# A change to a kernel

A Trainium2 kernel in Tile for eight cores. Each change is traced through the code before it is run; then its result is given, and at the end why.

## The inputs

From the reference program:

~~~python
kernel_name = 'mk_conv_preact_d2_conv_nchw384_d61436'
def setup_float32(seed: int = 0):
    np.random.seed(seed)
    _w = jnp.asarray
    def _rec_inputs():
        import jax
        import jax.numpy as jnp
        _gk = jax.random.key(0)
        x = -0.0003483 + 1 * jax.random.normal(jax.random.fold_in(_gk, 1), (1, 384, 192, 192), jnp.float32)
        return x
    x = _rec_inputs()
    def _L0_conv_setup():
        import jax, jax.numpy as jnp
        import numpy as np
        from jax import lax
        DIM = 384
        HEADS = 8
        DS = 2
        def _topk_softmax(attn, kk):
            idx = lax.top_k(attn, kk)[1]
            mask = jax.nn.one_hot(idx, attn.shape[-1], dtype=attn.dtype).sum(-2)
            return jax.nn.softmax(jnp.where(mask > 0, attn, -jnp.inf), axis=-1)
        key = jax.random.key(0)
        ks = jax.random.split(key, 6)
        d = DIM
        x = jax.random.normal(ks[0], (1, d, 192, 192), jnp.float32)
        w_qkv = jax.random.normal(ks[1], (3 * d, d), jnp.float32) * 0.02
        b_qkv = jnp.zeros((3 * d,), jnp.float32)
        w_dw = jax.random.normal(ks[2], (3 * d, 1, 3, 3), jnp.float32) * 0.1
        b_dw = jnp.zeros((3 * d,), jnp.float32)
        w_proj = jax.random.normal(ks[3], (d, d), jnp.float32) * 0.02
        b_proj = jnp.zeros((d,), jnp.float32)
        temperature = jnp.ones((HEADS, 1, 1), jnp.float32)
        a1 = jnp.array([0.2], jnp.float32)
        a2 = jnp.array([0.2], jnp.float32)
        a3 = jnp.array([0.2], jnp.float32)
        a4 = jnp.array([0.2], jnp.float32)
        return {'x': x, 'w_qkv': w_qkv, 'b_qkv': b_qkv, 'w_dw': w_dw, 'b_dw': b_dw, 'w_proj': w_proj, 'b_proj': b_proj, 'temperature': temperature, 'a1': a1, 'a2': a2, 'a3': a3, 'a4': a4}
    _L0_conv_all = _L0_conv_setup()
    _L0_conv_in = {k: v for k, v in _L0_conv_all.items() if k in ('w_qkv', 'b_qkv', 'w_dw', 'b_dw', 'w_proj', 'b_proj', 'temperature', 'a1', 'a2', 'a3', 'a4', )}
    del _L0_conv_all
    def _L1_conv_setup():
        import jax, jax.numpy as jnp
        import numpy as np
        STRIDE = 1
        PAD = 3
        def _dwconv(x, w, stride, pad):
            C = x.shape[1]
            return jax.lax.conv_general_dilated(x, w, window_strides=(stride, stride), padding=[(pad, pad), (pad, pad)], dimension_numbers=('NCHW', 'OIHW', 'NCHW'), feature_group_count=C)
        key = jax.random.key(0)
        k1, k2 = jax.random.split(key)
        x = jax.random.normal(k1, (16, 384, 64, 64), dtype=jnp.float32)
        k_sz = 7
        fan_out = 1 * k_sz * k_sz
        std = np.sqrt(2.0 / fan_out).astype(np.float32)
        weight = jax.random.normal(k2, (384, 1, k_sz, k_sz), dtype=jnp.float32) * std
        return {'x': x, 'weight': weight}
    _L1_conv_all = _L1_conv_setup()
    _L1_conv_in = {k: v for k, v in _L1_conv_all.items() if k in ('weight', )}
    del _L1_conv_all
    return {
        "x": x,
        "L0_conv_w_qkv": _L0_conv_in["w_qkv"],
        "L0_conv_b_qkv": _L0_conv_in["b_qkv"],
        "L0_conv_w_dw": _L0_conv_in["w_dw"],
        "L0_conv_b_dw": _L0_conv_in["b_dw"],
        "L0_conv_w_proj": _L0_conv_in["w_proj"],
        "L0_conv_b_proj": _L0_conv_in["b_proj"],
        "L0_conv_temperature": _L0_conv_in["temperature"],
        "L0_conv_a1": _L0_conv_in["a1"],
        "L0_conv_a2": _L0_conv_in["a2"],
        "L0_conv_a3": _L0_conv_in["a3"],
        "L0_conv_a4": _L0_conv_in["a4"],
        "L1_conv_weight": _L1_conv_in["weight"],
    }
def setup_inputs():
    return {k: jnp.asarray(v).astype(jnp.bfloat16) for k, v in setup_float32(0).items()}
~~~

## The kernel

This version passes the check below. Lines that stand in the diff are not repeated here, as marked.

~~~python
import numpy as np
import ml_dtypes
import concourse.bass as bass
from concourse import mybir
from concourse.libnrt import ArmIdentity, get_dma_mask_from_physical
from concourse.kernels.custom_comms.mesh import tile_mesh_allgather_device, tile_mesh_alltoall_device
BF = mybir.dt.bfloat16
F32 = mybir.dt.float32
ALU = mybir.AluOpType
ACTF = mybir.ActivationFunctionType
AX = mybir.AxisListType
GROUPS = [list(range(8))]
NPX = 12 * 192 * 192
KS = (24, 32, 36, 38)
SEGS = ((0, 1, 2), (2, 3, 4, 5), (5, 6, 7))
BLKS = ((0, 1, 2), (1, 2, 3, 4), (3, 4, 5))
SOFF = (0, 3, 7)
BOFF = (0, 192, 448)
def input_shard_spec():
    return {"L1_conv_weight": (("core_a", "core_b", "hbm"), None, None, None)}
class Pack:
    def __init__(self):
        self.parts, self.n = {}, 0
    def add(self, name, a):
        a = np.asarray(a, np.float64)
        p, shape = a.shape[0], a.shape[1:]
        w = int(np.prod(shape))
        self.parts[name] = (p, shape, self.n, a.reshape(p, w))
        self.n += w
    def array(self, dt):
        out = np.zeros((128, self.n))
        for p, _, o, a in self.parts.values():
            out[:p, o:o + a.shape[1]] = a
        return np.ascontiguousarray(out).astype(dt)
    def view(self, tile, name):
        p, shape, o, a = self.parts[name]
        v = tile[0:p, o:o + a.shape[1]]
        if len(shape) == 2:
            v = v.rearrange("p (a b) -> p a b", a=shape[0])
        return v
def kernel(tc, ins, outs):
    nc = tc.nc
    pid = nc.partition_id()
    x = ins["x"][:, :, :, :].rearrange("o c h w -> (o c) h w")
    xk = x.rearrange("(k p) h w -> p k h w", p=128)
    ch = np.arange(384)
    ind = np.zeros((128, 3, 32)); indT = np.zeros((32, 3, 128))
    ind[ch % 128, ch // 128, ch // 12] = 1
    indT[ch // 12, ch // 128, ch % 128] = 1
    perm = np.zeros((49, 49))
    idx = np.arange(49).reshape(7, 7)
    for k in range(4):
        for o_, i_ in zip(idx.ravel(), np.rot90(idx, k).ravel()):
            perm[i_, o_] += 0.25
    segm = np.zeros((128, 10)); oh48 = np.zeros((128, 3, 48)); same = np.zeros((128, 7, 128)); hsel = np.zeros((8, 3, 128))
    pairs = [(a, t) for t in range(3) for a in range(3) if set(SEGS[a]) & set(SEGS[t])]
    for t in range(3):
        for p in range(128):
            c = 128 * t + p
            segm[p, SOFF[t] + SEGS[t].index(c // 48)] = 1
            oh48[p, t, c % 48] = 1
            hsel[c // 48, t, p] = 1
    for i, (a, t) in enumerate(pairs):
        same[:, i, :] = ((128 * a + np.arange(128))[:, None] // 48) == ((128 * t + np.arange(128))[None, :] // 48)
    hmask = np.ones((104, 2)); hmask[0:4, 0] = 0; hmask[100:104, 1] = 0
    upw = np.zeros((96, 192)); upw[np.arange(192) // 2, np.arange(192)] = 1
    CB = Pack()
    CB.add("eye", np.eye(128)); CB.add("ind", ind); CB.add("perm", perm); CB.add("upw", upw); CB.add("eye64", np.concatenate([np.eye(64), np.eye(64)]))
    CE = Pack()
    CE.add("ind", ind); CE.add("indT", indT); CE.add("hsel", hsel)
    CF = Pack()
    CF.add("segm", segm); CF.add("oh48", oh48)
    CF.add("hmask", hmask); CF.add("eye", np.eye(128)); CF.add("same", same)
    edge = np.ones((8, 2)); edge[0, 0] = 0; edge[7, 1] = 0
    t_cb = nc.inline_tensor(CB.array(ml_dtypes.bfloat16), name="c_bf")
    t_cf = nc.inline_tensor(CF.array(np.float32), name="c_f32")
    t_ce = nc.inline_tensor(CE.array(np.float32), name="c_early")
    t_edge = nc.inline_tensor(edge.astype(np.float32), name="c_edge")
    AW = 207 * 7
    Ad = nc.dram_tensor("Ad", [48, AW], BF)
    Td = nc.dram_tensor("Td", [104, 48, 728], BF)
    NCH = 8
    CC = 48 // NCH
    Od = nc.dram_tensor("Od", [48, 192, 192], BF)
    Ld = nc.dram_tensor("Ld", [8, 48, 192 * 192], BF)
    const = tc.sbuf_pool(name="const", bufs=1)
# ... lines 87 to 92 stand in the diff
    xs_ = cp.tile([128, 3, 28, 192], BF, name="xs_", tag="xs")
    wqkv_n = s1.tile([128, 12, 384], BF, name="wqkv_n", tag="qT")
    wp_n = wqkv_n[:, 9:12]
    w7 = cp.tile([48, 49], BF, name="w7")
    edg = cp.tile([128, 2], F32, name="edg")
    b_q = cp.tile([128, 9], BF, name="b_q")
    b_d = cp.tile([128, 18], BF, name="b_d")
    dw = cp.tile([128, 9, 9], BF, name="dw")
    b_pj = cp.tile([1, 384], BF, name="b_pj")
    tmp8 = cp.tile([8, 1], BF, name="tmp8")
    a_b = cp.tile([128, 4], BF, name="a_b")
    wq = ins["L0_conv_w_qkv"][:, :].rearrange("(t p) c -> p t c", p=128)
    with nc.allow_non_contiguous_dma(reason="small"):
        nc.scalar.dma_start(out=cb[:], in_=t_cb[:, :])
        nc.scalar.dma_start(out=dw[:], in_=ins["L0_conv_w_dw"][:, :, :, :].rearrange("(t p) a i j -> p t (a i j)", p=128))
        for k in range(3):
            nc.sync.dma_start(out=xs_[:, k, 2:26, :], in_=xk[:, k, bass.ds(pid * 24, 24), :])
        nc.scalar.dma_start(out=w7[:], in_=ins["L1_conv_weight"][:, :, :, :].rearrange("c a i j -> c (a i j)"))
        nc.sync.dma_start(out=wqkv_n[:, 0:9], in_=wq[:, :])
        nc.scalar.dma_start(out=ce[:], in_=t_ce[:, :])
        nc.sync.dma_start(out=xs_[:, :, 0:2, :], in_=xk[:, :, bass.ds((pid * 24 + 190) % 192, 2), :])
        nc.sync.dma_start(out=xs_[:, :, 26:28, :], in_=xk[:, :, bass.ds((pid * 24 + 24) % 192, 2), :])
        nc.sync.dma_start(out=wp_n, in_=ins["L0_conv_w_proj"][:, :].rearrange("(t p) c -> p t c", p=128))
        nc.gpsimd.dma_start(out=b_q[:], in_=ins["L0_conv_b_qkv"][:].rearrange("(t p) -> p t", p=128))
        for j in range(2):
            nc.gpsimd.dma_start(out=b_d[64 * j:64 * j + 64], in_=ins["L0_conv_b_dw"][:].rearrange("(t p) -> p t", p=64))
        nc.gpsimd.dma_start(out=edg[:], in_=t_edge[:, :][bass.ds(pid, 1), :].broadcast_to([128, 2]))
        nc.sync.dma_start(out=cf[:], in_=t_cf[:, :])
        nc.sync.dma_start(out=b_pj[:], in_=ins["L0_conv_b_proj"][:].rearrange("(o c) -> o c", o=1))
        nc.sync.dma_start(out=tmp8[:], in_=ins["L0_conv_temperature"][:, :, :].rearrange("h a b -> h (a b)"))
        for i in range(4):
            nc.sync.dma_start(out=a_b[:, i:i + 1], in_=ins[f"L0_conv_a{i+1}"][:].rearrange("(o a) -> o a", o=1).broadcast_to([128, 1]))
    ey, indb, perm_t, upw_t, ey64 = (CB.view(cb, n) for n in ("eye", "ind", "perm", "upw", "eye64"))
    ind32, indTt, hsel_t = (CE.view(ce, n) for n in ("ind", "indT", "hsel"))
    segm_t, oh_t, hm, ey32, same_t = (CF.view(cf, n) for n in ("segm", "oh48", "hmask", "eye", "same"))
    ones32 = cp.tile([128, 1], F32, name="ones32")
    onesb = cp.tile([128, 104], BF, name="onesb")
    mhalf = cp.tile([128, 8], F32, name="mhalf")
    nc.vector.memset(ones32[:], 1.0)
    nc.vector.memset(onesb[:], 1.0)
    nc.vector.memset(mhalf[:], -0.5)
    psp_c = tc.psum_pool(name="psp", bufs=2)
    psp = psp_c.__enter__()
    def bankA(dt=F32):
# ... lines 137 to 158 stand in the diff
    pt = bankB(BF)
    nc.tensor.transpose(pt[0:49, 0, 0:48], w7[:], ey[0:48, 0:48])
    w7T = cp.tile([49, 48], BF, name="w7T")
# ... lines 162 to 180 stand in the diff
    for k in range(3):
        for i in range(36):
            nc.tensor.matmul(ps1[:, 0, 0:32], xc[:, k, 128 * i:128 * i + 128], indb[:, k, :], start=(n == 0), stop=(n == 107))
            n += 1
    sq = cp.tile([128, 3, 2], F32, name="sq")
    junk = cp.tile([128, 4608], BF, name="junk", tag="Z")
    for k in range(3):
        nc.scalar.activation(out=junk[:, 0:2688], in_=xc[:, k, 0:2688], func=ACTF.Square, accum_out=sq[:, k, 0:1])
        nc.vector.scalar_tensor_tensor(out=junk[:, 2688:4608], in0=xc[:, k, 2688:4608], scalar=1.0, in1=xc[:, k, 2688:4608],
                                       op0=ALU.mult, op1=ALU.mult, accum_out=sq[:, k, 1:2])
    sm1 = cp.tile([128, 32], F32, name="sm1")
    nc.vector.tensor_copy(out=sm1[:], in_=ps1[:, 0, 0:32])
    pst = bankB()
    nc.tensor.matmul(pst[0:32, 0, 0:1], sm1[:], ones32[:], start=True, stop=True)
    for k in range(3):
        nc.tensor.matmul(pst[0:32, 0, 2:4], ind32[:, k, :], sq[:, k, :], start=(k == 0), stop=(k == 2))
    st1 = cp.tile([32, 2], F32, name="st1")
    nc.vector.tensor_copy(out=st1[:, 0:1], in_=pst[0:32, 0, 0:1])
# ... lines 199 to 204 stand in the diff
        nc.vector.tensor_scalar(out=m2[:], in0=sums, scalar1=1.0 / NPX, scalar2=None, op0=ALU.mult)
        nc.vector.tensor_copy(out=mr[:, 0], in_=m2[:, 0])
        nc.vector.tensor_tensor(out=m2[:, 0], in0=m2[:, 0], in1=m2[:, 0], op=ALU.mult)
        nc.vector.scalar_tensor_tensor(out=m2[:, 1], in0=m2[:, 1], scalar=1e-5, in1=m2[:, 0], op0=ALU.add, op1=ALU.subtract)
        nc.gpsimd.tensor_tensor(out=mr[:, 1], in0=m2[:, 1], in1=mhalf[0:npart, 0:ng], op=ALU.pow)
        return mr
    s1s = cp.tile([32, 2], F32, name="s1s")
    nc.vector.tensor_reduce(out=s1s[:], in_=st1g[:].rearrange("p r f -> p f r"), axis=AX.X, op=ALU.add)
    mr1 = mean_rstd(s1s[:].unsqueeze(2), 32, 1, "mr1")
    pch = bankB()
# ... lines 215 to 221 stand in the diff
    mhl = cp.tile([128, 3, 2], BF, name="mhl")
    nc.vector.tensor_copy(out=mhl[:, :, 0], in_=chn[:, :, 0])
    nc.vector.tensor_tensor(out=mhl[:, :, 1], in0=chn[:, :, 0], in1=mhl[:, :, 0], op=ALU.subtract)
    pbi = bankB()
    for t in range(9):
        for k in range(3):
            nc.tensor.matmul(pbi[:, 0, 2 * t:2 * t + 2], wT[:, k, 128 * t:128 * t + 128], mhl[:, k, :], start=(k == 0), stop=(k == 2))
# ... lines 229 to 266 stand in the diff
    evp = evc.__enter__()
    def pads(tt):
# ... lines 269 to 275 stand in the diff
                for i in range(2):
                    rr = 4 * u + 2 * i
                    nc.tensor.matmul(pq[:, i, 0:384], wT[:, k, 128 * t:128 * t + 128], xs_[:, k, rr:rr + 2, :].rearrange("p h w -> p (h w)"),
                                     start=(k == 0), stop=(k == 2))
            ev = evp.tile([128, 2, 2, 192], BF, name="ev")
            nc.scalar.activation(out=ev[:].rearrange("p a b w -> p a (b w)"), in_=pq[:, :, 0:384], func=ACTF.Identity, bias=bias[:, t:t + 1])
# ... lines 282 to 287 stand in the diff
        ps = [bankB(), bankB()]
        for tap in range(9):
            di, dj = tap // 3, tap % 3
            for q in range(2):
                for i in range(2):
                    for j in range(2):
                        r0 = 6 * j + 3 * q + di
                        nc.tensor.matmul(ps[i][64 * j:64 * j + 64, q, 0:288], dg[64 * i:64 * i + 64, 9 * t + tap, :],
                                         src[64 * i:64 * i + 64, r0:r0 + 3, dj:dj + 96], start=(tap == 0), stop=(tap == 8))
# ... lines 297 to 319 stand in the diff
    for t in range(3):
        k0, kn = 384 + 48 * SEGS[t][0], 48 * len(SEGS[t])
        for n in range(12):
            nc.tensor.matmul(psS[:, 0, so:so + kn], qf[:, n, 128 * t:128 * t + 128], qf[:, n, k0:k0 + kn], start=(n == 0), stop=(n == 11))
        so += kn
    for a in range(2):
        for t in range(3):
            c0 = 384 * a + 128 * t
            for n in range(12):
                nc.tensor.matmul(psG[:, a, 128 * t:128 * t + 128], qf[:, n, c0:c0 + 128], qf[:, n, c0:c0 + 128], start=(n == 0), stop=(n == 11))
    pay = s1.tile([128, 150], F32, name="pay")
    sg = s1.tile([128, 10, 48], F32, name="sg", tag="sgb")
    nc.vector.tensor_tensor(out=sg[:], in0=psS[:, 0, 0:480].rearrange("p (s d) -> p s d", d=48), in1=segm_t.unsqueeze(2).broadcast_to([128, 10, 48]), op=ALU.mult)
    for t in range(3):
        nc.vector.tensor_reduce(out=pay[:, 48 * t:48 * t + 48], in_=sg[:, SOFF[t]:SOFF[t] + len(SEGS[t])].rearrange("p s d -> p d s"), axis=AX.X, op=ALU.add)
    gd = s1.tile([128, 2, 3, 128], F32, name="gd", tag="gda")
    for a in range(2):
        nc.vector.tensor_tensor(out=gd[:, a], in0=psG[:, a, 0:384].rearrange("p (t c) -> p t c", t=3), in1=ey32.unsqueeze(1).broadcast_to([128, 3, 128]), op=ALU.mult)
# ... lines 338 to 417 stand in the diff
    pt = bankB(BF)
    for i in range(10):
        nc.tensor.transpose(pt[:, i // 7, 128 * (i % 7):128 * (i % 7) + 128], bdp[:, i].rearrange("p a c -> p (a c)"), ey)
    nc.vector.tensor_copy(out=AT[:, 0:7].rearrange("p b c -> p (b c)"), in_=pt[:, 0, 0:896])
    nc.scalar.copy(out=AT[:, 7:10].rearrange("p b c -> p (b c)"), in_=pt[:, 1, 0:384])
    g = s1.tile([128, 3, 2, 576], BF, name="g", tag="pool")
    PT = s1.tile([96, 8, 12, 48], BF, name="PT", tag="qT")
    tP = xsT
    psm = psp.tile([128, 2, 512], F32, name="pa", tag="pa")
    for q in range(2):
        for t in range(3):
            ps = bankB()
            nb = len(BLKS[t])
            for bi, B in enumerate(BLKS[t]):
                for j in range(2):
                    nc.tensor.matmul(ps[:, j, 0:288], AT[64 * j:64 * j + 64, BOFF[t] // 64 + bi, :], vd[64 * j:64 * j + 64, B, 288 * q:288 * q + 288],
                                     start=(bi == 0), stop=(bi == nb - 1))
            nc.scalar.activation(out=g[:, t, :, 288 * q:288 * q + 288], in_=ps[:, :, 0:288], func=ACTF.Gelu)
    n = 0
    for q in range(2):
        for j in range(2):
            for i in range(3):
                r = 6 * j + 3 * q + i
                if n % 2 == 0:
                    ps = bankB()
                o_ = ps[0:96, n % 2, 0:384]
                nc.tensor.matmul(o_, onesb[0:1, 0:96], b_pj[:], start=True, stop=False)
                for t in range(3):
                    nc.tensor.matmul(o_, g[:, t, j, 96 * (3 * q + i):96 * (3 * q + i) + 96], wpT[:, t, :], start=False, stop=(t == 2))
                nc.scalar.copy(out=PT[:, :, r, :], in_=o_.rearrange("p (s c) -> p s c", s=8))
                n += 1
            rs = slice(6 * j + 3 * q, 6 * j + 3 * q + 3)
            nc.vector.tensor_tensor(out=tP[:, :, rs], in0=PT[:, :, rs], in1=xsT[:, :, rs], op=ALU.add)
            nc.vector.tensor_tensor(out=tP[:, :, rs], in0=tP[:, :, rs], in1=PT[:, :, rs], op=ALU.mult)
    for r in range(12):
        for f, src in ((0, PT), (1, tP)):
            nc.tensor.matmul(psm[0:104, f, 0:384], onesb[0:96, :], src[:, :, r, :], start=(r == 0), stop=(r == 11))
    p1r = bankB()
    for f in range(2):
        nc.tensor.matmul(p1r[0:104, 0, 32 * f:32 * f + 32], st1[:, f:f + 1].broadcast_to([32, 104]), ey32[0:32, 0:32], start=True, stop=True)
    st1r = cp.tile([104, 2, 32], F32, name="st1r")
    nc.vector.tensor_copy(out=st1r[:].rearrange("p f g -> p (f g)"), in_=p1r[0:104, 0, 0:64])
    st2a = cp.tile([104, 2, 32], F32, name="st2a")
    for f in range(2):
        nc.vector.tensor_reduce(out=st2a[:, f], in_=psm[0:104, f, 0:384].rearrange("p (g c) -> p g c", c=12), axis=AX.X, op=ALU.add)
    st2 = cp.tile([104, 8, 8], F32, name="st2")
    for f in range(2):
        nc.vector.scalar_tensor_tensor(out=st2[:, :, 4 * f:4 * f + 4], in0=st2a[:, f].rearrange("p (s g) -> p s g", g=4), scalar=4.0,
                                       in1=st1r[:, f].rearrange("p (s g) -> p s g", g=4), op0=ALU.mult, op1=ALU.add)
    PTr = cp.tile([96, 100, 48], BF, name="PTr", tag="Z")
    nc.gpsimd.memset(PTr[:, 0:2], 0.0)
    nc.gpsimd.memset(PTr[:, 98:100], 0.0)
    tile_mesh_alltoall_device(tc, PTr[:, 2:98].rearrange("p (r l) c -> p r (l c)", r=8), PT[:].rearrange("p s r c -> p s (r c)"), replica_groups=GROUPS)
    st2g = cp.tile([104, 8, 8], F32, name="st2g")
    tile_mesh_alltoall_device(tc, st2g[:], st2[:], replica_groups=GROUPS)
    s2s = cp.tile([104, 8], F32, name="s2s")
    nc.vector.tensor_reduce(out=s2s[:], in_=st2g[:].rearrange("p r f -> p f r"), axis=AX.X, op=ALU.add)
    mr2 = mean_rstd(s2s[:].rearrange("p (f g) -> p f g", f=2), 104, 4, "mr2")
# ... lines 476 to 481 stand in the diff
    psp_c = tc.psum_pool(name="psp2", bufs=2)
    psp = psp_c.__enter__()
    s2c = tc.sbuf_pool(name="s2", bufs=3)
    s2 = s2c.__enter__()
    odv = Od[:, :, :].rearrange("c (b p) w -> b p c w", b=2)
    ov = outs[0][:, :, :, :].rearrange("o c h w -> (o c) (h w)")
    ovr = outs[0][:, :, :, :].rearrange("o c (b p) w -> b p (o c) w", b=2)
    def arms(engine):
        for arm in tc.SwitchCoreId([engine], n=128):
            r = arm.logical % 8
            tgt = next(a for a in (ArmIdentity(k, n=128) for k in range(128)) if a.logical == arm.logical - r)
            yield arm, r, tgt
    with tc.collective(replica_groups=GROUPS, shared_outs=[Ld[:, :, :]], sems=NCH) as cc:
        for q in range(NCH):
            c0 = CC * q
            PD = s2.tile([96, 100, 2, CC], BF, name="PD")
            (nc.vector.tensor_copy if q == 0 else nc.scalar.copy)(out=PD[:], in_=PTr[:, :, c0:c0 + CC].unsqueeze(2).broadcast_to([96, 100, 2, CC]))
            PDf = PD[:].rearrange("p l d c -> p (l d) c")
            for (a, z) in ((c0, c0 + 4), (c0 + 4, c0 + 6)) if (c0 % 12) == 0 else ((c0, c0 + 2), (c0 + 2, c0 + 6)):
                gq = a // 12
                for b in range(2):
                    pu = bankA()
                    for c in range(a, z):
                        lr0 = 48 * b
                        nc.tensor.matmul(pu[0:104, (c - a) // 2, 192 * ((c - a) % 2):192 * ((c - a) % 2) + 192],
                                         PDf[:, 2 * lr0:2 * lr0 + 104, c - c0], upw_t, start=True, stop=True)
                    nb = (z - a) // 2
                    xv = xr[:, a:z, b, 4:196].rearrange("p (n e) w -> p n e w", e=2)
                    nc.vector.scalar_tensor_tensor(out=xv, in0=xv, scalar=nm[:, b, gq:gq + 1], in1=pu[0:104, 0:nb, 0:384].rearrange("p n (e w) -> p n e w", e=2),
                                                   op0=ALU.subtract, op1=ALU.add)
            o = s2.tile([104, CC, 2, 192], BF, name="o")
            for c in range(c0, c0 + CC):
                gq = c // 12
                T = T1 if c < 24 else T2
                pc = psp.tile([128, 2, 512], F32, name="pb", tag="pb")
                pv = pc[0:104, 0, 0:384].rearrange("p (b w) -> p b w", b=2)
                for dj in range(7):
                    nc.tensor.matmul(pv, T[:, c % 24, :, dj], xr[:, c, :, 1 + dj:193 + dj], start=(dj == 0), stop=(dj == 6))
                tt = s2.tile([104, 2, 192], BF, name="tt")
                nc.scalar.activation(out=tt[:], in_=pv, func=ACTF.Identity, bias=mr2[:, 0, gq:gq + 1], scale=mr2[:, 1, gq:gq + 1])
                nc.vector.tensor_tensor(out=o[:, c - c0], in0=tt[:], in1=xr[:, c, :, 4:196], op=ALU.add)
            for arm, r, tgt in arms(mybir.EngineType.SP):
                for b in range(2):
                    if r:
                        nc.sync.dma_start(out=odv[b][:, c0:c0 + CC, :], in_=o[4:100, :, b, :])
                    else:
                        nc.sync.dma_start(out=ovr[b][:, c0:c0 + CC, :], in_=o[4:100, :, b, :])
            for arm, r, tgt in arms(mybir.EngineType.Pool):
                if r:
                    mask = get_dma_mask_from_physical(int(arm) % 128, int(tgt) % 128)
                    src = Od[c0:c0 + CC, :, :].rearrange("c h w -> c (h w)")
                    cc.remote_dma(Ld[r, c0:c0 + CC, :], src, remote_sem=cc.sems[q], pid=tgt.pa.pnc, routing_id=tgt.pa.rid, dma_engine_mask=mask)
                else:
                    if q == 0:
                        cc.wait_entry_barrier(synchronizes=[Ld[:, :, :]])
                    cc.wait_inc(cc.sems[q], 80, acquire=[Ld[1:8, c0:c0 + CC, :]])
            for arm, r, tgt in arms(mybir.EngineType.SP):
                if r == 0:
                    nc.sync.dma_start(out=ov.rearrange("(r c) f -> r c f", r=8)[1:8, c0:c0 + CC], in_=Ld[1:8, c0:c0 + CC, :])
    for z in (s2c, psp_c, const):
        z.__exit__(None, None, None)
~~~

## The check

Each version is built for the chip and then run in the instruction-level simulator with its race detector on. The run must end, and the outputs must be finite and agree with the reference within bounds. A version can fail by a data race, a semaphore race, a deadlock, NaN or inf, wrong values, a read of memory that it has not written, or a refusal by the build. The simulator fills memory that was never written with NaN and refuses most reads of bytes that still belong to an earlier tile. Tile gives a tile its slot at its first write; tiles of one tag take their slots in the order in which the code first writes them, while other ready work may be reordered; a deadlock over slots is found when the kernel is built. The race detector takes semaphore waits and drains, with what follows from them, as order. Queue order serves between TensorE's matmuls and transposes, except in the row-tile case below; on another engine it does not order a compute instruction's write after an earlier compute instruction's read, whatever the distance. It also counts as data races, when nothing orders them, two engines on one PSUM bank and 32-partition quadrant, reads included; two matmuls from different row tiles of one tiling mode into one bank and quadrant; and two Pool instructions in which different Q7 cores both read or both write the same 16 partitions, the cores being counted from each operand's start partition. A wait on an engine's compute instruction covers its earlier compute instructions. Most reads of SBUF or PSUM bytes last written under another tensor's name are refused, padding included.

## Change 1, to the kernel above

~~~diff
--- before.py
+++ after.py
@@ -87,6 +87,9 @@
     cp = const.__enter__()
     s1c = tc.sbuf_pool(name="s1", bufs=1)
     s1 = s1c.__enter__()
+    ET = mybir.EngineType
+    msc = tc.manual_schedule(engines={ET.PE, ET.DVE, ET.Activation, ET.Pool, ET.SP})
+    msc.__enter__()
     cb = cp.tile([128, CB.n], BF, name="cb")
     cf = cp.tile([128, CF.n], F32, name="cf")
     ce = s1.tile([128, CE.n], F32, name="ce", tag="pool")
@@ -137,22 +140,6 @@
         return psp.tile([128, 2, 512] if dt == F32 else [128, 2, 1024], dt, name="pa", tag="pa")
     def bankB(dt=F32):
         return psp.tile([128, 2, 512] if dt == F32 else [128, 2, 1024], dt, name="pb", tag="pb")
-    wT = cp.tile([128, 3, 1152], BF, name="wT")
-    for k in range(3):
-        pt = bankB(BF)
-        for t in range(9):
-            nc.tensor.transpose(pt[:, t // 8, 128 * (t % 8):128 * (t % 8) + 128], wqkv_n[:, t, 128 * k:128 * k + 128], ey)
-        nc.scalar.copy(out=wT[:, k, 0:1024], in_=pt[:, 0, :])
-        nc.scalar.copy(out=wT[:, k, 1024:1152], in_=pt[:, 1, 0:128])
-    wpT = cp.tile([128, 3, 384], BF, name="wpT")
-    pt = bankB(BF)
-    for k in range(3):
-        for t in range(3):
-            c0 = 384 * k + 128 * t
-            nc.tensor.transpose(pt[:, c0 // 1024, c0 % 1024:c0 % 1024 + 128], wp_n[:, t, 128 * k:128 * k + 128], ey)
-    wpf = wpT[:].rearrange("p k o -> p (k o)")
-    nc.vector.tensor_copy(out=wpf[:, 0:1024], in_=pt[:, 0, :])
-    nc.vector.tensor_copy(out=wpf[:, 1024:1152], in_=pt[:, 1, 0:128])
     dg = cp.tile([128, 81, 64], BF, name="dg")
     nc.gpsimd.tensor_tensor(out=dg[:], in0=ey64.unsqueeze(1).broadcast_to([128, 81, 64]),
                             in1=dw[:].rearrange("p t f -> p (t f)").unsqueeze(2).broadcast_to([128, 81, 64]), op=ALU.mult)
@@ -162,19 +149,12 @@
     nc.vector.tensor_copy(out=w7T[:], in_=pt[0:49, 0, 0:48])
     p7 = bankB()
     nc.tensor.matmul(p7[0:48, 0, 0:49], w7T[:], perm_t, start=True, stop=True)
-    Asb = cp.tile([48, 207, 7], BF, name="Asb", tag="Z")
+    Asb = s1.tile([48, 207, 7], BF, name="Asb", tag="xsT")
     nc.vector.memset(Asb[:], 0.0)
     for d in range(7):
         nc.vector.tensor_copy(out=Asb[:, 103 + 3 - d, :], in_=p7[0:48, 0, 7 * d:7 * d + 7])
     nc.sync.dma_start(out=Ad[:, :], in_=Asb[:].rearrange("c u d -> c (u d)"))
     Adh = Ad[:, :].tensor
-    ptp = bankB()
-    tm8 = cp.tile([8, 1], F32, name="tm8")
-    nc.vector.tensor_copy(out=tm8[:], in_=tmp8[:])
-    for t in range(3):
-        nc.tensor.matmul(ptp[:, 0, t:t + 1], hsel_t[:, t, :], tm8[:], start=True, stop=True)
-    tmp_c = cp.tile([128, 3], F32, name="tmp_c")
-    nc.vector.tensor_copy(out=tmp_c[:], in_=ptp[:, 0, 0:3])
     xc = xs_[:, :, 2:26, :].rearrange("p k h w -> p k (h w)")
     ps1 = bankA()
     n = 0
@@ -199,6 +179,16 @@
     nc.vector.tensor_reduce(out=st1[:, 1:2], in_=pst[0:32, 0, 2:4], axis=AX.X, op=ALU.add)
     st1g = cp.tile([32, 8, 2], F32, name="st1g")
     tile_mesh_allgather_device(tc, st1g[:], st1[:], "R p f -> S p R f", replica_groups=GROUPS)
+    wT = cp.tile([128, 3, 1152], BF, name="wT")
+    for k in range(3):
+        pt = bankB(BF)
+        for t in range(9):
+            nc.tensor.transpose(pt[:, t // 8, 128 * (t % 8):128 * (t % 8) + 128], wqkv_n[:, t, 128 * k:128 * k + 128], ey)
+        nc.scalar.copy(out=wT[:, k, 0:1024], in_=pt[:, 0, :])
+        nc.scalar.copy(out=wT[:, k, 1024:1152], in_=pt[:, 1, 0:128])
+    xs2v = s1.tile([128, 3, 12, 192], BF, name="xs2v", tag="qT")
+    xs2 = cp.tile([128, 3, 12, 96], BF, name="xs2", tag="Z")
+    nc.vector.tensor_tensor(out=xs2v[:], in0=xs_[:, :, 2:26:2, :], in1=xs_[:, :, 3:26:2, :], op=ALU.add)
     def mean_rstd(sums, npart, ng, name):
         mr = cp.tile([npart, 2, ng], F32, name=name)
         m2 = cp.tile([npart, 2, ng], F32, name=name + "t")
@@ -215,7 +205,7 @@
     for k in range(3):
         nc.tensor.matmul(pch[:, 0, 2 * k:2 * k + 2], indTt[:, k, :], mr1[:].rearrange("p f o -> p (f o)"), start=True, stop=True)
     chn = cp.tile([128, 3, 2], F32, name="chn")
-    nc.vector.tensor_copy(out=chn[:].rearrange("p k f -> p (k f)"), in_=pch[:, 0, 0:6])
+    ag1_done = nc.vector.tensor_copy(out=chn[:].rearrange("p k f -> p (k f)"), in_=pch[:, 0, 0:6])
     for (a, z) in ((0, 128), (128, 1152)):
         for k in range(3):
             nc.vector.tensor_scalar(out=wT[:, k, a:z], in0=wT[:, k, a:z], scalar1=chn[:, k, 1:2], scalar2=None, op0=ALU.mult)
@@ -229,38 +219,34 @@
     bias = cp.tile([128, 9], F32, name="bias")
     nc.vector.tensor_reduce(out=bias[:], in_=pbi[:, 0, 0:18].rearrange("p (t f) -> p t f", f=2), axis=AX.X, op=ALU.add)
     nc.vector.tensor_tensor(out=bias[:], in0=b_q[:], in1=bias[:], op=ALU.subtract)
+    ptp = bankB()
+    tm8 = cp.tile([8, 1], F32, name="tm8")
+    nc.vector.tensor_copy(out=tm8[:], in_=tmp8[:])
+    for t in range(3):
+        nc.tensor.matmul(ptp[:, 0, t:t + 1], hsel_t[:, t, :], tm8[:], start=True, stop=True)
+    tmp_c = cp.tile([128, 3], F32, name="tmp_c")
+    nc.vector.tensor_copy(out=tmp_c[:], in_=ptp[:, 0, 0:3])
     bd32 = cp.tile([128, 18], F32, name="bd32")
     nc.vector.tensor_copy(out=bd32[:], in_=b_d[:])
-    xs2v = s1.tile([128, 3, 12, 192], BF, name="xs2v", tag="qT")
-    xs2 = cp.tile([128, 3, 12, 96], BF, name="xs2", tag="Z")
-    nc.vector.tensor_tensor(out=xs2v[:], in0=xs_[:, :, 2:26:2, :], in1=xs_[:, :, 3:26:2, :], op=ALU.add)
-    nc.vector.tensor_tensor(out=xs2[:], in0=xs2v[:, :, :, 0::2], in1=xs2v[:, :, :, 1::2], op=ALU.add)
-    xsT = s1.tile([96, 8, 12, 48], BF, name="xsT")
-    for r0 in range(0, 12, 4):
-        pt = bankA(BF)
-        for r in range(4):
-            for k in range(3):
-                c0 = 512 * (r % 2) + 128 * k
-                nc.tensor.transpose(pt[0:96, r // 2, c0:c0 + 128], xs2[:, k, r0 + r, :], ey)
-        for r in range(4):
-            nc.scalar.mul(out=xsT[:, :, r0 + r, :], in_=pt[0:96, r // 2, 512 * (r % 2):512 * (r % 2) + 384].rearrange("p (s c) -> p s c", s=8), mul=0.5)
+    xh = x.rearrange("c h w -> h c w")
+    first_bg = [True]
+    def gate(d):
+        if first_bg[0]:
+            tc.add_manual_dep(d.ins, ag1_done.ins.name, mybir.DependencyInfo(mybir.DependencyClass.Sync, mybir.DependencyReason.DATA), reason="background loads after the first exchange")
+            first_bg[0] = False
     xr = cp.tile([104, 48, 2, 200], BF, name="xr")
-    nc.vector.memset(xr[:, :, :, 0:4], 0.0)
-    nc.vector.memset(xr[:, :, :, 196:200], 0.0)
-    nc.vector.memset(xr[0:4, :, 0, 4:196], 0.0)
-    nc.vector.memset(xr[96:104, :, 1, 4:196], 0.0)
-    xh = x.rearrange("c h w -> h c w")
+    T1 = cp.tile([104, 24, 104, 7], BF, name="T1")
+    for q in range(16):
+        src = bass.AP(Adh, 3 * q * AW + 103 * 7, [[AW, 3], [-7, 104], [1, 728]])
+        d = nc.sync.dma_start(out=Td[:, 3 * q:3 * q + 3, :].rearrange("p c f -> c p f"), in_=src)
+        gate(d)
+    def load_T(T, half):
+        for q in range(4):
+            nc.sync.dma_start(out=T[:, 6 * q:6 * q + 6].rearrange("p c m d -> p c (m d)"), in_=Td[:, 24 * half + 6 * q:24 * half + 6 * q + 6, :])
     for q in range(8):
         cs = slice(6 * q, 6 * q + 6)
         nc.sync.dma_start(out=xr[4:104, cs, 0, 4:196], in_=xh[0:100, bass.ds(pid * 48 + 6 * q, 6), :])
         nc.sync.dma_start(out=xr[0:100, cs, 1, 4:196], in_=xh[92:192, bass.ds(pid * 48 + 6 * q, 6), :])
-    T1 = cp.tile([104, 24, 104, 7], BF, name="T1")
-    for q in range(16):
-        src = bass.AP(Adh, 3 * q * AW + 103 * 7, [[AW, 3], [-7, 104], [1, 728]])
-        nc.sync.dma_start(out=Td[:, 3 * q:3 * q + 3, :].rearrange("p c f -> c p f"), in_=src)
-    def load_T(T, half):
-        for q in range(4):
-            nc.sync.dma_start(out=T[:, 6 * q:6 * q + 6].rearrange("p c m d -> p c (m d)"), in_=Td[:, 24 * half + 6 * q:24 * half + 6 * q + 6, :])
     load_T(T1, 0)
     qkp = s1.tile([128, 6, 14, 98], BF, name="qkp", tag="pool")
     evc = tc.sbuf_pool(name="ev", bufs=2)
@@ -269,7 +255,7 @@
         nc.vector.memset(tt[:, :, :, 0:1], 0.0)
         nc.vector.memset(tt[:, :, :, 97:98], 0.0)
     pads(qkp)
-    def qkv_tile(t, dst):
+    def qkv_tile(t, dst, hook=None):
         for u in range(7):
             pq = bankA()
             for k in range(3):
@@ -282,6 +268,8 @@
             vm = evp.tile([128, 2, 192], BF, name="vm")
             nc.vector.tensor_tensor(out=vm[:], in0=ev[:, :, 0, :], in1=ev[:, :, 1, :], op=ALU.max)
             nc.vector.tensor_tensor(out=dst[:, 2 * u:2 * u + 2, 1:97], in0=vm[:, :, 0::2], in1=vm[:, :, 1::2], op=ALU.max)
+            if hook:
+                hook()
         nc.vector.tensor_scalar(out=dst[:, 0, 1:97], in0=dst[:, 0, 1:97], scalar1=edg[:, 0:1], scalar2=None, op0=ALU.mult)
         nc.vector.tensor_scalar(out=dst[:, 13, 1:97], in0=dst[:, 13, 1:97], scalar1=edg[:, 1:2], scalar2=None, op0=ALU.mult)
     def dw_tile(t, src, out, o0):
@@ -297,23 +285,47 @@
         for i in range(2):
             nc.scalar.activation(out=out[:, o0 + i].rearrange("p (q f) -> p q f", q=2), in_=ps[i][:, :, 0:288], func=ACTF.Identity,
                                  bias=bd32[:, 2 * t + i:2 * t + i + 1])
-    for t in range(6):
+    qkv_tile(0, qkp[:, 0])
+    wpT = cp.tile([128, 3, 384], BF, name="wpT")
+    pt = bankB(BF)
+    for k in range(3):
+        for t in range(3):
+            c0 = 384 * k + 128 * t
+            nc.tensor.transpose(pt[:, c0 // 1024, c0 % 1024:c0 % 1024 + 128], wp_n[:, t, 128 * k:128 * k + 128], ey)
+    wpf = wpT[:].rearrange("p k o -> p (k o)")
+    nc.vector.tensor_copy(out=wpf[:, 0:1024], in_=pt[:, 0, :])
+    nc.vector.tensor_copy(out=wpf[:, 1024:1152], in_=pt[:, 1, 0:128])
+    nc.vector.tensor_tensor(out=xs2[:], in0=xs2v[:, :, :, 0::2], in1=xs2v[:, :, :, 1::2], op=ALU.add)
+    xsT = s1.tile([96, 8, 12, 48], BF, name="xsT", tag="xsT")
+    for r0 in range(0, 12, 4):
+        pt = bankA(BF)
+        for r in range(4):
+            for k in range(3):
+                c0 = 512 * (r % 2) + 128 * k
+                nc.tensor.transpose(pt[0:96, r // 2, c0:c0 + 128], xs2[:, k, r0 + r, :], ey)
+        for r in range(4):
+            nc.scalar.mul(out=xsT[:, :, r0 + r, :], in_=pt[0:96, r // 2, 512 * (r % 2):512 * (r % 2) + 384].rearrange("p (s c) -> p s c", s=8), mul=0.5)
+    nc.vector.memset(xr[:, :, :, 0:4], 0.0)
+    nc.vector.memset(xr[:, :, :, 196:200], 0.0)
+    nc.vector.memset(xr[0:4, :, 0, 4:196], 0.0)
+    nc.vector.memset(xr[96:104, :, 1, 4:196], 0.0)
+    for t in range(1, 6):
         qkv_tile(t, qkp[:, t])
     qk_h = cp.tile([128, 12, 576], BF, name="qk_h", tag="Z")
+    qkT = s1.tile([96, 6, 2, 768], BF, name="qkT", tag="qT")
+    def flip(t):
+        pt = bankA(BF)
+        for i in range(2):
+            for u in range(6):
+                nc.tensor.transpose(pt[0:96, i, 128 * u:128 * u + 128], qk_h[:, 2 * t + i, 96 * u:96 * u + 96], ey)
+            o_ = qkT[:, :, :, 128 * t + 64 * i:128 * t + 64 * i + 64]
+            i_ = pt[0:96, i, 0:768].rearrange("p (u j c) -> p u j c", j=2, c=64)
+            (nc.vector.tensor_copy if i == 0 else nc.scalar.copy)(out=o_, in_=i_)
     for t in range(6):
         dw_tile(t, qkp[:, t], qk_h, 2 * t)
-    qkT = s1.tile([96, 6, 2, 768], BF, name="qkT", tag="qT")
-    for u in range(6):
-        pt = bankA(BF)
-        for B in range(12):
-            nc.tensor.transpose(pt[0:96, B // 6, 128 * (B % 6):128 * (B % 6) + 128], qk_h[:, B, 96 * u:96 * u + 96], ey)
-        for hb in range(2):
-            o_ = qkT[:, u, :, 384 * hb:384 * hb + 384].rearrange("p j (b c) -> p j b c", c=64)
-            i_ = pt[0:96, hb, 0:768].rearrange("p (b j c) -> p j b c", j=2, c=64)
-            if hb == 0:
-                nc.vector.tensor_copy(out=o_, in_=i_)
-            else:
-                nc.scalar.copy(out=o_, in_=i_)
+        if t:
+            flip(t - 1)
+    flip(5)
     qf = qkT[:].rearrange("p u j c -> p (u j) c")
     psS, psG = bankB(), bankB()
     so = 0
@@ -338,80 +350,112 @@
     nc.vector.tensor_reduce(out=pay[:, 144:150], in_=gd[:].rearrange("p a t c -> p (a t) c"), axis=AX.X, op=ALU.add)
     payg = s1.tile([128, 8, 150], F32, name="payg")
     tile_mesh_allgather_device(tc, payg[:], pay[:], "R p f -> S p R f", replica_groups=GROUPS)
+    bdA = s1.tile([128, 640], BF, name="bdA")
+    nc.vector.memset(bdA[:], 0.0)
+    def softmax():
+        def bc(ap, n):
+            return ap.unsqueeze(2).broadcast_to([128, 3, n])
+        smx = s1.tile([128, 1300], F32, name="smx", tag="qT")
+        so_ = [0]
+        def small(a, b=None):
+            w = a * (b or 1)
+            v = smx[:, so_[0]:so_[0] + w]
+            so_[0] += w
+            return v.rearrange("p (a b) -> p a b", a=a) if b else v
+        S = small(150)
+        nc.vector.tensor_reduce(out=S[:], in_=payg[:].rearrange("p r f -> p f r"), axis=AX.X, op=ALU.add)
+        yield
+        nc.vector.tensor_scalar(out=S[:, 144:150], in0=S[:, 144:150], scalar1=1e-24, scalar2=None, op0=ALU.max)
+        yield
+        rn = small(2, 3)
+        nc.gpsimd.tensor_tensor(out=rn[:].rearrange("p a j -> p (a j)"), in0=S[:, 144:150], in1=mhalf[:, 0:6], op=ALU.pow)
+        yield
+        dk = small(3, 48)
+        nc.vector.tensor_tensor(out=dk[:], in0=oh_t, in1=bc(rn[:, 1], 48), op=ALU.mult)
+        yield
+        prk = bankB()
+        for t in range(3):
+            pl = [(i, a) for i, (a, tt) in enumerate(pairs) if tt == t]
+            for n, (i, a) in enumerate(pl):
+                nc.tensor.matmul(prk[:, 0, 48 * t:48 * t + 48], same_t[:, i, :], dk[:, a, :], start=(n == 0), stop=(n == len(pl) - 1))
+        nc.vector.tensor_tensor(out=rn[:, 0], in0=rn[:, 0], in1=tmp_c[:], op=ALU.mult)
+        yield
+        L = small(3, 48)
+        nc.vector.tensor_tensor(out=L[:], in0=S[:, 0:144].rearrange("p (j f) -> p j f", j=3), in1=bc(rn[:, 0], 48), op=ALU.mult)
+        yield
+        nc.vector.tensor_tensor(out=L[:], in0=L[:], in1=prk[:, 0, 0:144].rearrange("p (j f) -> p j f", j=3), op=ALU.mult)
+        yield
+        srt = small(3, 40)
+        wk = small(3, 48)
+        for it in range(5):
+            for j in range(3):
+                src = L[:, j] if it == 0 else wk[:, j]
+                nc.vector.max(out=srt[:, j, 8 * it:8 * it + 8], in_=src)
+                yield
+                if it < 4:
+                    nc.vector.match_replace(out=wk[:, j], in_to_replace=srt[:, j, 8 * it:8 * it + 8], in_values=src, imm_value=-1e30)
+                    yield
+        mx = srt[:, :, 0:1]
+        sE = small(3, 38)
+        nc.vector.tensor_tensor(out=sE[:], in0=srt[:, :, 0:38], in1=mx.broadcast_to([128, 3, 38]), op=ALU.subtract)
+        yield
+        nc.scalar.activation(out=sE[:], in_=sE[:], func=ACTF.Exp)
+        yield
+        E = small(3, 48)
+        nc.vector.tensor_tensor(out=E[:], in0=L[:], in1=mx.broadcast_to([128, 3, 48]), op=ALU.subtract)
+        yield
+        nc.scalar.activation(out=E[:], in_=E[:], func=ACTF.Exp)
+        yield
+        Z = small(4, 3)
+        lo = 0
+        for i, kk in enumerate(KS):
+            nc.vector.tensor_reduce(out=Z[:, i], in_=sE[:, :, lo:kk], axis=AX.X, op=ALU.add)
+            yield
+            if i:
+                nc.vector.tensor_tensor(out=Z[:, i], in0=Z[:, i], in1=Z[:, i - 1], op=ALU.add)
+                yield
+            lo = kk
+        nc.vector.reciprocal(out=Z[:], in_=Z[:])
+        yield
+        nc.vector.tensor_tensor(out=Z[:], in0=Z[:], in1=a_b[:].unsqueeze(2).broadcast_to([128, 4, 3]), op=ALU.mult)
+        yield
+        acc = small(3, 48)
+        mk = small(3, 48)
+        for i, kk in enumerate(KS):
+            d_ = acc if i == 0 else mk
+            nc.vector.tensor_tensor(out=d_[:], in0=L[:], in1=srt[:, :, kk - 1:kk].broadcast_to([128, 3, 48]), op=ALU.is_ge)
+            yield
+            nc.vector.tensor_tensor(out=d_[:], in0=d_[:], in1=bc(Z[:, i], 48), op=ALU.mult)
+            yield
+            if i:
+                nc.vector.tensor_tensor(out=acc[:], in0=acc[:], in1=mk[:], op=ALU.add)
+                yield
+        nc.vector.tensor_tensor(out=acc[:], in0=acc[:], in1=E[:], op=ALU.mult)
+        yield
+        for t in range(3):
+            ns = len(SEGS[t])
+            o0 = BOFF[t] + 48 * SEGS[t][0] - 64 * BLKS[t][0]
+            nc.vector.tensor_tensor(out=bdA[:, o0:o0 + 48 * ns].rearrange("p (s d) -> p s d", d=48), in0=acc[:, t].unsqueeze(1).broadcast_to([128, ns, 48]),
+                                    in1=segm_t[:, SOFF[t]:SOFF[t] + ns].unsqueeze(2).broadcast_to([128, ns, 48]), op=ALU.mult)
+            yield
     vp = s1.tile([128, 3, 14, 98], BF, name="vp", tag="pool")
     pads(vp)
-    for t in range(3):
-        qkv_tile(6 + t, vp[:, t])
+    smg = softmax()
+    def hook(n=4):
+        for _ in range(n):
+            next(smg, None)
+    qkv_tile(6, vp[:, 0])
+    hook(7)
+    for t in (1, 2):
+        qkv_tile(6 + t, vp[:, t], hook)
     T2 = cp.tile([104, 24, 104, 7], BF, name="T2", tag="xs")
     vd = cp.tile([128, 6, 576], BF, name="vd", tag="Z")
     for t in range(3):
         dw_tile(6 + t, vp[:, t], vd, 2 * t)
+        hook(8)
     load_T(T2, 1)
-    bdA = s1.tile([128, 640], BF, name="bdA")
-    nc.vector.memset(bdA[:], 0.0)
-    def bc(ap, n):
-        return ap.unsqueeze(2).broadcast_to([128, 3, n])
-    smx = s1.tile([128, 1300], F32, name="smx", tag="qT")
-    so_ = [0]
-    def small(a, b=None):
-        w = a * (b or 1)
-        v = smx[:, so_[0]:so_[0] + w]
-        so_[0] += w
-        return v.rearrange("p (a b) -> p a b", a=a) if b else v
-    S = small(150)
-    nc.vector.tensor_reduce(out=S[:], in_=payg[:].rearrange("p r f -> p f r"), axis=AX.X, op=ALU.add)
-    nc.vector.tensor_scalar(out=S[:, 144:150], in0=S[:, 144:150], scalar1=1e-24, scalar2=None, op0=ALU.max)
-    rn = small(2, 3)
-    nc.gpsimd.tensor_tensor(out=rn[:].rearrange("p a j -> p (a j)"), in0=S[:, 144:150], in1=mhalf[:, 0:6], op=ALU.pow)
-    dk = small(3, 48)
-    nc.vector.tensor_tensor(out=dk[:], in0=oh_t, in1=bc(rn[:, 1], 48), op=ALU.mult)
-    prk = bankB()
-    for t in range(3):
-        pl = [(i, a) for i, (a, tt) in enumerate(pairs) if tt == t]
-        for n, (i, a) in enumerate(pl):
-            nc.tensor.matmul(prk[:, 0, 48 * t:48 * t + 48], same_t[:, i, :], dk[:, a, :], start=(n == 0), stop=(n == len(pl) - 1))
-    nc.vector.tensor_tensor(out=rn[:, 0], in0=rn[:, 0], in1=tmp_c[:], op=ALU.mult)
-    L = small(3, 48)
-    nc.vector.tensor_tensor(out=L[:], in0=S[:, 0:144].rearrange("p (j f) -> p j f", j=3), in1=bc(rn[:, 0], 48), op=ALU.mult)
-    nc.vector.tensor_tensor(out=L[:], in0=L[:], in1=prk[:, 0, 0:144].rearrange("p (j f) -> p j f", j=3), op=ALU.mult)
-    srt = small(3, 40)
-    wk = small(3, 48)
-    for it in range(5):
-        for j in range(3):
-            src = L[:, j] if it == 0 else wk[:, j]
-            nc.vector.max(out=srt[:, j, 8 * it:8 * it + 8], in_=src)
-            if it < 4:
-                nc.vector.match_replace(out=wk[:, j], in_to_replace=srt[:, j, 8 * it:8 * it + 8], in_values=src, imm_value=-1e30)
-    mx = srt[:, :, 0:1]
-    sE = small(3, 38)
-    nc.vector.tensor_tensor(out=sE[:], in0=srt[:, :, 0:38], in1=mx.broadcast_to([128, 3, 38]), op=ALU.subtract)
-    nc.scalar.activation(out=sE[:], in_=sE[:], func=ACTF.Exp)
-    E = small(3, 48)
-    nc.vector.tensor_tensor(out=E[:], in0=L[:], in1=mx.broadcast_to([128, 3, 48]), op=ALU.subtract)
-    nc.scalar.activation(out=E[:], in_=E[:], func=ACTF.Exp)
-    Z = small(4, 3)
-    lo = 0
-    for i, kk in enumerate(KS):
-        nc.vector.tensor_reduce(out=Z[:, i], in_=sE[:, :, lo:kk], axis=AX.X, op=ALU.add)
-        if i:
-            nc.vector.tensor_tensor(out=Z[:, i], in0=Z[:, i], in1=Z[:, i - 1], op=ALU.add)
-        lo = kk
-    nc.vector.reciprocal(out=Z[:], in_=Z[:])
-    nc.vector.tensor_tensor(out=Z[:], in0=Z[:], in1=a_b[:].unsqueeze(2).broadcast_to([128, 4, 3]), op=ALU.mult)
-    acc = small(3, 48)
-    mk = small(3, 48)
-    for i, kk in enumerate(KS):
-        d_ = acc if i == 0 else mk
-        nc.vector.tensor_tensor(out=d_[:], in0=L[:], in1=srt[:, :, kk - 1:kk].broadcast_to([128, 3, 48]), op=ALU.is_ge)
-        nc.vector.tensor_tensor(out=d_[:], in0=d_[:], in1=bc(Z[:, i], 48), op=ALU.mult)
-        if i:
-            nc.vector.tensor_tensor(out=acc[:], in0=acc[:], in1=mk[:], op=ALU.add)
-    nc.vector.tensor_tensor(out=acc[:], in0=acc[:], in1=E[:], op=ALU.mult)
-    for t in range(3):
-        ns = len(SEGS[t])
-        o0 = BOFF[t] + 48 * SEGS[t][0] - 64 * BLKS[t][0]
-        nc.vector.tensor_tensor(out=bdA[:, o0:o0 + 48 * ns].rearrange("p (s d) -> p s d", d=48), in0=acc[:, t].unsqueeze(1).broadcast_to([128, ns, 48]),
-                                in1=segm_t[:, SOFF[t]:SOFF[t] + ns].unsqueeze(2).broadcast_to([128, ns, 48]), op=ALU.mult)
+    for _ in smg:
+        pass
     AT = s1.tile([128, 10, 128], BF, name="AT", tag="gda")
     bdp = s1.tile([128, 10, 2, 64], BF, name="bdp", tag="sgb")
     nc.vector.tensor_copy(out=bdp[:], in_=bdA[:].rearrange("p (b c) -> p b c", c=64).unsqueeze(2).broadcast_to([128, 10, 2, 64]))
@@ -476,6 +520,7 @@
     nm = cp.tile([104, 2, 4], F32, name="nm")
     for b in range(2):
         nc.vector.tensor_scalar(out=nm[:, b], in0=mr2[:, 0], scalar1=hm[:, b:b + 1], scalar2=None, op0=ALU.mult)
+    msc.__exit__(None, None, None)
     psp_c.__exit__(None, None, None)
     evc.__exit__(None, None, None)
     s1c.__exit__(None, None, None)
~~~

### Trace

1. Hunks, in order.
 - `tc.manual_schedule(engines={PE, DVE, Activation, Pool, SP})` opens after `s1` and closes after `nm`.
 - The `wT` and `wpT` transposes leave the preamble.
 - `Asb` moves from tag "Z" to `s1` tag "xsT"; the `ptp`/`tm8`/`tmp_c` block leaves.
 - `wT` and the `xs2v` add come back after the first allgather. `xs2v` has tag "qT", `xs2` tag "Z".
 - `chn`'s copy is named `ag1_done`, and `ptp` returns after `bias`.
 - The `Td` writes are gated and placed before the `xr` loads; the `xr` memsets leave.
 - `qkv_tile` gains `hook`.
 - `qkv_tile(0)`, then `wpT`, `xs2`, `xsT` and the `xr` memsets stand before tiles 1 to 5.
 - `flip(t)` replaces the `u` loop for `qkT`.
 - Softmax becomes a generator advanced by `hook`, using `smx` and `prk`.

2. Manual schedule. Does order change meaning? The call names all five engines. Read with its name, each then takes its instructions in the order written. The scheduler can no longer pull later ready work ahead on an engine, so every slot wait must be met by work that stands earlier or on an engine that can get there.

3. `Asb`. Does "xsT" grow? Asb is 207·7·2 = 2898 bytes per partition and xsT is 8·12·48·2 = 9216, so the slot is unchanged. Asb's last reader is the DMA to `Ad`, which depends only on early work. xsT is first written after `qkv_tile(0)`. Closed.

4. `wT` after the allgather. Its source `wqkv_n[:, t, ...]` is loaded by DMA at the start, and `wT` is written before `nc.vector.tensor_scalar(out=wT...)`. The two ACT copies per `k` cover columns 0..1151. Closed.

5. `xs2v`, tag "qT", `s1` with bufs=1. Who holds the slot? `wqkv_n = s1.tile([128, 12, 384], BF, name="wqkv_n", tag="qT")` does, and `wp_n = wqkv_n[:, 9:12]` is a view of that same tile. The first write of `xs2v` is `nc.vector.tensor_tensor(out=xs2v[:], ...)`, now right after the `wT` block. The slot is freed only once every accessor of `wqkv_n` is done. In the old order the `wpT` transposes stood before `xs2v`. They now read `wp_n[:, t, 128 * k:...]` after `qkv_tile(0, qkp[:, 0])`.

6. Can those nine transposes run before the `xs2v` add? They are PE instructions standing after the matmuls of `qkv_tile(0)`. Those read `wT[:, k, 0:128]`, scaled on DVE by `chn[:, k, 1:2]`. `chn` comes from `pch`, which needs `mr1` from `mean_rstd`, whose DVE instructions stand after the `xs2v` add. The chain is:
 - the DVE add waits for the release of `wqkv_n`;
 - the release waits for the PE transposes of `wp_n`;
 - these stand on PE behind `pch` and `qkv_tile(0)`;
 - `pch` waits for the DVE work in `mean_rstd`;
 - that work stands on DVE behind the add.

 This is a cycle. It has no second slot (bufs=1), no alternative engine (`nc.vector` is explicit) and no freedom to reorder. Were DVE free to reorder, `mean_rstd` could go first; step 2 removes that. The cycle does not depend on timing.

7. `xr` memsets. Do they overlap the loads? The DMA `xr[0:100, cs, 1, 4:196]` writes partitions 0..99 of half 1. `nc.vector.memset(xr[96:104, :, 1, 4:196], 0.0)` writes 96..103, so 96..99 overlap. Formerly the memset came first and the load overwrote rows 188..191 (92+96 to 92+99). Now the memset comes later in the code, so the WAW dependency makes it last and those four image rows become zero for all 48 channels. The convolution and residual would then be wrong at the bottom of the image. This is a second fault, of values. For half 0, the memset covers 0..3 and the load 4..103: disjoint. Columns 0:4 and 196:200 are disjoint from 4:196.

8. Gate. `d` is the first `Td` write, and `ag1_done` is earlier in the code. Later SP DMAs queue behind it in issue order only. The `Td` reads in `load_T` still carry their own dependency on the writes. No wait by `ag1_done` on `Td` appears, so the gate itself closes no cycle.

9. Tag "pool": `ce`, then `qkp`, `vp`, `g`. Does moving `ptp` strand `hsel_t`? Its matmuls stand before `pads(qkp)` on DVE, and so does the work that they need, `tm8`, copied just before, included. Closed, unlike step 5.

10. Tag "Z": `junk`, `xs2`, `qk_h`, `vd`, `PTr`. `xs2` is written after `qkv_tile(0)` and read by its transposes before `dw_tile(0)` writes `qk_h`. Closed.

11. `flip(t)`. With t=0 it reads `qk_h[:, 0]` and `[:, 1]` and writes `qkT` columns 0..63 and 64..127; with t=5, columns 640..767. Each transpose puts (j, c) in 128 columns, and `(u j c)` matches the former layout. It runs one tile behind `dw_tile`, with 6·128 = 768 bf16 columns within one bank per `i`. Coverage is complete.

12. Softmax and `hook`. `prk` is a bankB tile alive over yields; could `dw_tile` want both "pb" slots first? The yields are S, max, rn, dk, then prk with rn, L, and L·prk as the seventh. `hook(7)` before tile 7 consumes exactly these, and `qkv_tile` uses bankA only, so `prk` is finished before any `dw_tile`. `smx` takes "qT" after `qkT`, whose readers are the psS/psG matmuls ahead of `payg`. By `for _ in smg: pass`, `bdA` is complete before `bdp`. Closed.

13. Weighing. Step 6 is certain on every schedule the manual order allows, and it is met when slots and waits are resolved, before any data is computed. Step 7 would give wrong values, but only if the kernel ran. The forecast is a deadlock over the single "qT" slot between `wqkv_n` (through `wp_n`) and `xs2v`, found by the build.

Verdict before the run: it deadlocks (chance of passing: 3 in 100).

### Result

The version deadlocked.

~~~text
concourse.bass_interp.DeadlockException: Deadlock detected!
Tile xs2v_343 (needed by I-345, InstTensorTensor from kernel.py::191) is waiting for a slot of tag 'qT' of pool 's1' (bufs=1); all of that tag's slots are held by wqkv_n_113.
If the tiles on a line above must be live at the same time, raise bufs= for their tag or give some of them another tag.
Core 0, ins I-347, InstTensorReduce from kernel.py::202 deadlocked waiting for instruction I-345, InstTensorTensor from kernel.py::191 to start in instruction I-347
Core 0, ins I-350, InstTensorScalarPtr from kernel.py::195 deadlocked waiting for instruction I-347, InstTensorReduce from kernel.py::202 to complete in instruction I-350
Core 0, ins I-351, InstTensorCopy from kernel.py::196 deadlocked waiting for instruction I-350, InstTensorScalarPtr from kernel.py::195 to complete in instruction I-351
Core 0, ins I-352, InstTensorTensor from kernel.py::197 deadlocked waiting for instruction I-350, InstTensorScalarPtr from kernel.py::195 to complete in instruction I-352
Core 0, ins I-352, InstTensorTensor from kernel.py::197 deadlocked waiting for instruction I-351, InstTensorCopy from kernel.py::196 to complete in instruction I-352
Core 0, ins I-353, InstTensorScalarPtr from kernel.py::198 deadlocked waiting for instruction I-350, InstTensorScalarPtr from kernel.py::195 to complete in instruction I-353
Core 0, ins I-353, InstTensorScalarPtr from kernel.py::198 deadlocked waiting for instruction I-352, InstTensorTensor from kernel.py::197 to complete in instruction I-353
Core 0, ins I-354, InstTensorTensor from kernel.py::199 deadlocked waiting for instruction I-350, InstTensorScalarPtr from kernel.py::195 to complete in instruction I-354
Core 0, ins I-354, InstTensorTensor from kernel.py::199 deadlocked waiting for instruction I-353, InstTensorScalarPtr from kernel.py::198 to complete in instruction I-354
Core 0, ins I-356, InstMatmult from concourse/kernels/
~~~

## Trying a fix

Steps 5 and 6 found this: `xs2v_343` (I-345, line 191) waits for the slot of `wqkv_n_113`; I-347 at line 202 and `mean_rstd` wait behind it. The `wpT` transposes must precede the add. Step 7's zeroing of loaded rows is mended too.

~~~diff
--- before.py
+++ after.py
@@ -187,4 +187,13 @@
         nc.scalar.copy(out=wT[:, k, 0:1024], in_=pt[:, 0, :])
         nc.scalar.copy(out=wT[:, k, 1024:1152], in_=pt[:, 1, 0:128])
+    wpT = cp.tile([128, 3, 384], BF, name="wpT")
+    pt = bankB(BF)
+    for k in range(3):
+        for t in range(3):
+            c0 = 384 * k + 128 * t
+            nc.tensor.transpose(pt[:, c0 // 1024, c0 % 1024:c0 % 1024 + 128], wp_n[:, t, 128 * k:128 * k + 128], ey)
+    wpf = wpT[:].rearrange("p k o -> p (k o)")
+    nc.vector.tensor_copy(out=wpf[:, 0:1024], in_=pt[:, 0, :])
+    nc.vector.tensor_copy(out=wpf[:, 1024:1152], in_=pt[:, 1, 0:128])
     xs2v = s1.tile([128, 3, 12, 192], BF, name="xs2v", tag="qT")
     xs2 = cp.tile([128, 3, 12, 96], BF, name="xs2", tag="Z")
@@ -236,4 +245,5 @@
             first_bg[0] = False
     xr = cp.tile([104, 48, 2, 200], BF, name="xr")
+    nc.vector.memset(xr[96:104, :, 1, 4:196], 0.0)
     T1 = cp.tile([104, 24, 104, 7], BF, name="T1")
     for q in range(16):
@@ -287,13 +297,4 @@
                                  bias=bd32[:, 2 * t + i:2 * t + i + 1])
     qkv_tile(0, qkp[:, 0])
-    wpT = cp.tile([128, 3, 384], BF, name="wpT")
-    pt = bankB(BF)
-    for k in range(3):
-        for t in range(3):
-            c0 = 384 * k + 128 * t
-            nc.tensor.transpose(pt[:, c0 // 1024, c0 % 1024:c0 % 1024 + 128], wp_n[:, t, 128 * k:128 * k + 128], ey)
-    wpf = wpT[:].rearrange("p k o -> p (k o)")
-    nc.vector.tensor_copy(out=wpf[:, 0:1024], in_=pt[:, 0, :])
-    nc.vector.tensor_copy(out=wpf[:, 1024:1152], in_=pt[:, 1, 0:128])
     nc.vector.tensor_tensor(out=xs2[:], in0=xs2v[:, :, :, 0::2], in1=xs2v[:, :, :, 1::2], op=ALU.add)
     xsT = s1.tile([96, 8, 12, 48], BF, name="xsT", tag="xsT")
@@ -309,5 +310,4 @@
     nc.vector.memset(xr[:, :, :, 196:200], 0.0)
     nc.vector.memset(xr[0:4, :, 0, 4:196], 0.0)
-    nc.vector.memset(xr[96:104, :, 1, 4:196], 0.0)
     for t in range(1, 6):
         qkv_tile(t, qkp[:, t])
~~~

All reads of `wqkv_n` now stand before the first write of `xs2v`, so the slot frees without `mean_rstd`. The other shared tags with `bufs=1` also finish each tile before the next is first written. The `xr` loads overwrite partitions 96 to 99 again, and the remaining memsets touch other bytes. No tile is added. The risk left is the manual order inside the exchanges and left-out lines, and the direction of the gate's dependency. Chance of passing: 76 in 100.

The patched version passed the check.

The pass confirms that the patch cures the deadlock; the patched version was not run on a chip. It keeps the manual order and gives up part of the move: the `wpT` block stands ahead of the first `qkv_tile`, so VectorE reaches `mean_rstd` only after its two copies. Giving `wp_n` a tile outside tag "qT" is another place to mend. The memset hunk was not tested alone.

## Why change 1 failed

The deciding rule is slot release with `bufs=1`, from the message, together with the order written in the code: a view keeps its whole tile's slot until the view's last reader is done. In the kernel before the change the `wpT` transposes stood before the add into `xs2v`. For step 7's overlap, of two writes to the same bytes the later in the code stays; there the memset of `xr` stood before the loads.

On a chip. The build stops while the instructions are being ordered, so no program exists and nothing reaches a chip.

The trace in hindsight. Steps 5 and 6 decided it and hold. Step 2 rested on the name `manual_schedule`; the message, where the reduce waits for the add to start, settles that order for VectorE. The printed part of the message does not reach the `wp_n` transposes, whose place on TensorE is read from the code. Step 7's second fault was never run alone, but it stands in the printed code; the patched version puts that one memset back ahead of the loads and leaves the other three late, where they touch no loaded bytes. Its pass also bears out the closings of steps 9 to 12, whose lines it keeps.

To carry over. When a change moves readers of a tile later under a manual schedule, check every view of that tile: the next tile of its tag with `bufs=1` must not be written, on an in-order engine, ahead of work those readers depend on. When it moves a memset, check which loads overwrite part of it.
